# A change to a kernel

A Trainium2 kernel in raw Bass. Each change is traced through the code before it is run; then its result is given, and at the end why.

## The inputs

From the reference program:

~~~python
kernel_name = 'mk_gnn_preln_d2_gnn_r8_076e07'
~~~

The reference program's inputs, by name, type and shape:

~~~text
x: float32 [6250, 256]
src: int32 [100000]
dst: int32 [100000]
edge_type_6: int32 [100000]
node_type_3: int32 [6250]
L0_gnn_Wk: float32 [3, 256, 256]
L0_gnn_bk: float32 [3, 256]
L0_gnn_Wq: float32 [3, 256, 256]
L0_gnn_bq: float32 [3, 256]
L0_gnn_Wv: float32 [3, 256, 256]
L0_gnn_bv: float32 [3, 256]
L0_gnn_Wa: float32 [3, 256, 256]
L0_gnn_ba: float32 [3, 256]
L0_gnn_rel_pri: float32 [6, 4]
L0_gnn_rel_att: float32 [6, 4, 64, 64]
L0_gnn_rel_msg: float32 [6, 4, 64, 64]
L0_gnn_skip: float32 [3]
L0_gnn_ln_g: float32 [3, 256]
L0_gnn_ln_b: float32 [3, 256]
L1_gnn_W: float32 [256, 256]
L1_gnn_att_src: float32 [4, 64]
L1_gnn_att_dst: float32 [4, 64]
L1_gnn_bias: float32 [256]
L1_gnn_gamma: float32 [256]
L1_gnn_beta: float32 [256]
~~~

## The kernel

This version passes the check below. Parts that the changes do not touch are left out, as marked.

~~~python
from contextlib import ExitStack
import concourse.bass as bass
from concourse import mybir
from concourse.alu_op_type import AluOpType as ALU
P = 128
N, D, H, DK, R, T = 6250, 256, 4, 64, 6, 3
E = 100000
NB = -(-N // P)
NP = NB * P
NLAST = N - (NB - 1) * P
SUP = 2 * P
NS = 392
EP = NS * SUP
PADDST = NP - 1
NV = NS + NB - 1
# ... lines 16 to 21 left out
CT = 8
CW = NC // CT
# ... lines 24 to 29 stand in the diff
F32, BF16, I32, I16 = mybir.dt.float32, mybir.dt.bfloat16, mybir.dt.int32, mybir.dt.int16
ACT = mybir.ActivationFunctionType
AX = mybir.AxisListType
ds, ts = bass.ds, bass.ts
# ... lines 34 to 36 left out
        self.engine, self.sem, self.n = engine, sem, 0
# ... lines 38 to 45 left out
    def sem(self, name):
        self.sems.append(self.nc.alloc_semaphore(name))
        return self.sems[-1]
# ... lines 49 to 54 left out
def scratch(nc):
    def d(name, shape, dt=F32):
        return nc.dram_tensor(name, shape, dt, kind="Internal").ap()
    return dict(
# ... lines 59 to 65 stand in the diff
        val=d("val_v", (NC * P, D)),
# ... lines 67 to 84 stand in the diff
            done(nc.gpsimd.iota(c["iota"][:], [[1, P]], base=0, channel_multiplier=0,
                                allow_small_or_imprecise_dtypes=True))
            done(nc.gpsimd.iota(c["piota"][:], [[0, 1]], base=0, channel_multiplier=1,
                                allow_small_or_imprecise_dtypes=True))
            done(nc.gpsimd.iota(c["npiota"][:], [[0, 1]], base=0, channel_multiplier=-1,
                                allow_small_or_imprecise_dtypes=True))
            done(nc.gpsimd.iota(c["pint"][:], [[0, 1]], base=0, channel_multiplier=1))
            done(nc.gpsimd.iota(c["nbeg"][:], [[P, NB]], base=0, channel_multiplier=0,
                                allow_small_or_imprecise_dtypes=True))
# ... lines 94 to 99 stand in the diff
    PC = E // 16
    G = 8
    fields = (("dst_o", dst), ("src_o", src), ("rel_o", etype))
    with Stage(nc) as tmp:
        def sb(name, shape, dt=F32):
            return tmp.enter_context(nc.sbuf_tensor(name, shape, dt))
# ... lines 106 to 115 left out
                def _(pool):
                    nc.gpsimd.memset(nxt[:], N).then_inc(s_z, 1)
# ... lines 118 to 128 left out
                def _(dve):
                    step = Chain(dve, s_st)
                    dve.wait_ge(s_in, 80)
                    step(nc.vector.tensor_tensor(down[:], nxt[:], cur[:, 0], ALU.is_lt))
                    nc.vector.tensor_reduce(total[:], down[:], AX.X, ALU.add).then_inc(s_t, 1)
                    dve.wait_ge(s_p, 1)
                    step(nc.vector.tensor_scalar(flag[:], ps[0:1, 0:1], 1.0, None, ALU.min))
                @block.tensor
                def _(pe):
                    pe.wait_ge(s_t, 1)
                    nc.tensor.matmul(ps[0:1, 0:1], total[:], c["ones"][0:EQ, 0:1], start=True, stop=True).then_inc(s_p, 1)
# ... lines 140 to 142 left out
def rank_edges(nc, dr, dst, fields, cur, EQ, EC, PC, G, tmp):
    def sb(name, shape, dt=F32):
        return tmp.enter_context(nc.sbuf_tensor(name, shape, dt))
# ... lines 146 to 155 left out
    before = sb("o_before", [EQ, PC])
    ids = sb("o_ids", [EQ, G], I32)
    vals = sb("o_vals", [EQ, 3, G], I32)
    s_init, s_in, s_free, s_conv, s_st, s_a, s_b, s_c, s_d, s_rank, s_ids, s_put, s_go = map(tmp.sem, (
        "o_init", "o_piece_in", "o_free", "o_converted", "o_steps", "o_a", "o_b", "o_c", "o_d", "o_rank", "o_ids", "o_put", "o_go"))
    with nc.Block() as block:
        @block.sync
        def _(sp):
            with sp.Fori(0, E // PC) as q:
                sp.wait_ge(s_free, q + 1)
                sp.dma_start(piece[:], dst[ts(q, PC)].rearrange("(o f) -> o f", o=1).to_broadcast([EQ, PC])).then_inc(s_in, 16)
# ... lines 167 to 199 left out
        def _(act):
            act.wait_ge(s_rank, 3 * (E // PC) + 1)
        @block.tensor
        def _(pe):
            pe.wait_ge(s_rank, 3 * (E // PC) + 1)
        @block.gpsimd
        def _(pool):
# ... lines 207 to 211 left out
            with pool.Fori(0, EC // G) as i:
# ... lines 213 to 216 left out
                for k in range(G):
                    for n, (name, _) in enumerate(fields):
                        nc.gpsimd.indirect_dma_start(out=dr[name], out_offset=bass.IndirectOffsetOnAxis(ap=ids[:, k:k + 1], axis=0),
                                                     in_=vals[:, n, k:k + 1], in_offset=None).then_inc(s_put, 16)
                pool.wait_ge(s_put, 16 * 3 * G * (i + 1))
                pool.sem_inc(s_go, 1)
def prepare_edges(nc, ctx, c, dr, src, dst, etype, ntype, x, xs, mv, scale, shift):
    def keep(name, shape, dt=F32):
        return ctx.enter_context(nc.sbuf_tensor(name, shape, dt))
# ... lines 226 to 232 stand in the diff
    with Stage(nc) as tmp:
        def sb(name, shape, dt=F32):
            return tmp.enter_context(nc.sbuf_tensor(name, shape, dt))
        def sem(name):
            return tmp.sem(name)
# ... lines 238 to 246 left out
        std = sb("std_x", [P, NB])
        turn = sb("turn", [P, 1])
        pplus = sb("pplus", [P, 1])
        viota = sb("viota", [P, NV])
# ... lines 251 to 267 left out
        ti = sb("ti", [NB, P], I32)
# ... lines 269 to 280 stand in the diff
            def _(pool):
                init = Chain(pool, s_init)
                init(nc.gpsimd.memset(ei[:, 0], PADDST))
                init(nc.gpsimd.memset(ei[:, 1], 0))
                init(nc.gpsimd.memset(ei[:, 2], 0))
                init(nc.gpsimd.memset(e_prev[:], PADDST))
                init(nc.gpsimd.memset(e_prev[0:1, 0, 0:1], -1))
                init(nc.gpsimd.memset(e_next[:], PADDST))
                init(nc.gpsimd.memset(ti[:], T))
                init(nc.gpsimd.memset(xs[:, NB - 1], 0.0))
                init(nc.gpsimd.iota(viota[:], [[1, NV]], base=0, channel_multiplier=0,
                                    allow_small_or_imprecise_dtypes=True))
                init(nc.gpsimd.iota(viota4[:], [[1, VT]], base=0, channel_multiplier=VT,
                                    allow_small_or_imprecise_dtypes=True))
                init(nc.gpsimd.iota(pplus[:], [[0, 1]], base=1, channel_multiplier=1,
                                    allow_small_or_imprecise_dtypes=True))
                pool.wait_ge(s_rec, 4 * NF * 16)
                pool.wait_ge(s_idx, 1)
                for t in range(VT):
# ... lines 300 to 305 stand in the diff
                sp.wait_ge(s_init, 11)
                for n, a in enumerate(flat):
                    sp.dma_start(ei[:, n, 0:3], a[0:3 * Q * SUP].rearrange("(t q s) -> q t s", t=3, s=SUP)).then_inc(s_dma, 16)
                    sp.dma_start(ei[0:tail, n, 3], a[3 * Q * SUP:full * SUP].rearrange("(q s) -> q s", s=SUP)).then_inc(s_dma, 16)
                    sp.dma_start(ei[tail:tail + 1, n, 3, 0:rest], a[full * SUP:E].rearrange("(q s) -> q s", q=1)).then_inc(s_dma, 16)
# ... lines 311 to 319 left out
                sp.dma_start(ti[NB - 1:NB, 0:NLAST], ntype[(NB - 1) * P:N].rearrange("(b p) -> b p", b=1)).then_inc(s_dma, 16)
# ... lines 321 to 327 left out
                sp.dma_start(dr["typeb"].rearrange("t (b p) -> b t p", p=P), tmh[:]).then_inc(s_ty, 16)
# ... lines 329 to 337 left out
            @block.vector
            def _(dve):
                step = Chain(dve, sem("prep_steps"))
                tt, tsc = nc.vector.tensor_tensor, nc.vector.tensor_scalar
                dve.wait_ge(s_init, 11)
                dve.wait_ge(s_dma, 19 * 16)
                step(nc.vector.tensor_copy(ef[:, :, F_DST], ei[:, 0]))
                step(tsc(ef[:, :, F_KV], ei[:, 1], float(R), None, ALU.mult))
                step(nc.vector.tensor_copy(ef[:, :, F_REL], ei[:, 2]))
# ... lines 347 to 363 left out
                tsc(cmp[0:NB - 1], viota[0:NB - 1], turn[0:NB - 1, 0:1], None, ALU.is_ge).then_inc(s_cmp, 1)
# ... lines 365 to 371 left out
                step(tsc(v["last"][:], lastf[:], c["piota"][:, 0:1], None, ALU.add))
                step(nc.vector.memset(v["same"][:, 0:1], 0.0))
# ... lines 374 to 385 stand in the diff
                    step(tsc(dq[0:NT, t], r[:, t, F_DST], b128[0:NT, t:t + 1], None, ALU.subtract))
                step(tsc(va[0:NT], dq[0:NT], 0.0, None, ALU.is_ge))
# ... lines 388 to 411 left out
                for n in range(8):
# ... lines 413 to 415 left out
                    for q in range(2):
                        src_ = psum[:, 2 * (n % 2) + q, 0:2 * NT].rearrange("p (j i) -> p j i", j=2)
                        ins = nc.vector.tensor_copy(o[:, 2 * k + q], src_)
# ... lines 419 to 427 stand in the diff
            @block.scalar
# ... lines 429 to 434 stand in the diff
                pe.wait_ge(s_cnt, 1)
                mm(psum[0:NB - 1, 0, 0:1], below[:, 0:NB - 1], c["ones"][0:Q, 0:1], start=True, stop=True).then_inc(s_ps, 1)
                pe.wait_ge(s_cmp, 1)
                mm(psum[:, 1, 0:NV], c["ones"][0:NB - 1, :], cmp[0:NB - 1, :], start=True, stop=True)
                for t in range(VT):
# ... lines 440 to 445 stand in the diff
                        pe.wait_ge(s_cp, n - 1)
# ... lines 447 to 451 left out
                            ins = nc.tensor.transpose(psum[:, 2 * (n % 2) + q, j * NT:(j + 1) * NT], a, c["ident"][0:NT, 0:NT])
                    ins.then_inc(s_tr, 1)
                pe.wait_ge(s_cp, 8)
                for t in range(T):
# ... lines 456 to 497 stand in the diff
            def place(n):
                return n, n % 4, n // 4
            for n in range(-1, LO):
                step(lambda d: place(n + d))
# ... lines 502 to 518 stand in the diff
                    for g in range(2):
                        for u in range(2):
                            sp.dma_start(rel[u * DK:(u + 1) * DK, n, g], w[:, 2 * g + u].rearrange("r d e -> d r e")).then_inc(w_in, 16)
# ... lines 522 to 655 stand in the diff
                        pe.wait_ge(kvT_done, b)
                    for n in range(4):
                        ins = nc.tensor.transpose(psU[:, n * P:(n + 1) * P], kv[:, n * P:(n + 1) * P], c["ident"][:])
                    ins.then_inc(tr2, 1)
                def relations(b, m, q):
                    pe.wait_ge(kvT_done, b + 1)
# ... lines 662 to 674 left out
                def step(at):
                    if blk(at(1)[0]):
                        turn(*at(1))
                    if blk(at(0)[0]):
                        product(*at(0))
                    if blk(at(-1)[0]):
                        relations(*at(-1))
# ... lines 682 to 693 stand in the diff
    with Stage(nc) as tmp:
        def sb(name, shape, dt=F32):
            return tmp.enter_context(nc.sbuf_tensor(f"{name}{L}", shape, dt))
        def sem(name):
            return tmp.sem(f"{name}{L}")
# ... lines 699 to 705 left out
        stage = sb("stage_att", [CW, 2, H, P])
        psB = tmp.enter_context(nc.psum_tensor(f"psB{L}", [P, 2, 512], F32))
# ... lines 708 to 714 left out
        wr = [sem("awr0_"), sem("awr1_")]
        NX = CT * (1 + (L == 1))
        with nc.Block() as block:
            @block.gpsimd
            def _(pool):
                for i in range(NI):
                    for g in range(SLOTS // GS):
                        pool.wait_ge(used, i * SLOTS + (g + 1) * GS)
                        pool.wait_ge(kept[g], 16 * (i + 1))
                        for k in range(g * GS, (g + 1) * GS):
                            nc.gpsimd.indirect_dma_start(
                                out=rows[:, k], out_offset=None, in_=table,
                                in_offset=bass.IndirectOffsetOnAxis(ap=index[:, i * SLOTS + k:i * SLOTS + k + 1], axis=0)).then_inc(got[k], 16)
            @block.sync
            def _(sp):
# ... lines 730 to 737 left out
                for n in range(NX):
                    a = dr["att"] if n < CT else dr["self_"]
                    sp.wait_ge(tr_out, n + 1)
                    sp.dma_start(a.rearrange("h (t c p) -> t c h p", t=CT, p=P)[n % CT], stage[:, n % 2]).then_inc(wr[n % 2], 16)
                for s in kept:
                    sp.wait_ge(s, 16 * (NI + 1))
                for s in wr:
                    sp.wait_ge(s, 16 * (NX // 2))
# ... lines 746 to 751 stand in the diff
                        pe.load(regs[u:u + 4], v["blk"][0:1, ds(i * (SLOTS // 2) + u, 4)])
                    blk = [pe.snap(r, min_val=0, max_val=NB - 1) for r in regs]
# ... lines 754 to 774 left out
                        ins = nc.tensor.transpose(psX[0:CW, n % 2, h * P:(h + 1) * P], a[:, h, n % CT * CW:(n % CT + 1) * CW], c["ident"][:])
# ... lines 776 to 834 left out
        def sb(name, shape, dt=F32):
            return tmp.enter_context(nc.sbuf_tensor(name, shape, dt))
        def sem(name):
            return tmp.sem(name)
# ... lines 839 to 857 left out
            def _(sp):
                for h in range(H):
                    sp.dma_start(rel[h * GR:(h + 1) * GR], dr["rel"].rearrange("(g s) -> g s", s=SL)).then_inc(f_in, 16)
                sp.dma_start(att[:], dr["att"].rearrange(view, g=GR)).then_inc(f_in, 16)
                run_flags(nc, dr, sp, a_in, ((fi, "first"), (la, "last")))
                sp.wait_ge(s_w, 1)
                sp.dma_start(dr["w0"].rearrange(view, g=GR), att[:]).then_inc(s_out, 16)
                sp.wait_ge(s_out, 16)
# ... lines 866 to 888 left out
            def _(pool):
                nc.gpsimd.memset(sel[:], 0.0).then_inc(s_set, 1)
# ... lines 891 to 893 left out
                nc.tensor.transpose(psF[0:1, 0:P], edge[:, 0, 0:1], c["ident"][:])
                nc.tensor.transpose(psF[0:1, P:2 * P], edge[:, 0, 1:2], c["ident"][:]).then_inc(f_turn, 1)
# ... lines 896 to 900 left out
                        ins = nc.tensor.transpose(psE[0:1, n % 2, k * P:(k + 1) * P], edge[:, n % 2, k:k + 1], c["ident"][:])
# ... lines 902 to 999 left out
    width = D + nh
    V8 = SLOTS // 2
    with Stage(nc) as tmp:
        def sb(name, shape, dt=F32):
            return tmp.enter_context(nc.sbuf_tensor(f"{name}{L}", shape, dt))
        def sem(name):
            return tmp.sem(f"{name}{L}")
# ... lines 1007 to 1014 left out
        w_in = [sem("w_in0_"), sem("w_in1_")]
        loaded = [sem(f"loaded{g}_") for g in range(4)]
        wv_done = [sem("wv_even_"), sem("wv_odd_")]
        w_tr, w_out, ww_done, hot_done, m_done, run_done, kept = map(sem, (
            "w_tr", "w_out", "ww_done", "vhot_done", "m_done", "run_done", "sum_kept"))
# ... lines 1020 to 1068 left out
            def _(pool):
                pool.sem_inc(wv_done[1], NG // 2)
                pool.wait_ge(w_out, CT)
                with pool.Fori(0, NI) as i:
                    for g in range(1, NG, 2):
                        weigh(pool, nc.gpsimd, i, g)
# ... lines 1075 to 1082 left out
                        ins = nc.tensor.transpose(psW[:, t % 2, h * P:h * P + CW], win[:, t % 2, h], c["ident"][0:CW, 0:CW])
# ... lines 1084 to 1116 left out
                        nc.vector.tensor_tensor(hot[:, g * GS:(g + 1) * GS], c["iota"][:].unsqueeze(1).to_broadcast([P, GS, P]),
                                                v["dr"][:, ts(i * NG + g, GS)].unsqueeze(2).to_broadcast([P, GS, P]),
                                                ALU.is_equal).then_inc(hot_done, 1)
# ... lines 1120 to 1132 left out
    K3 = 64 + T
    with Stage(nc) as tmp:
        def sb(name, shape, dt=F32):
            return tmp.enter_context(nc.sbuf_tensor(name, shape, dt))
        def sem(name):
            return tmp.sem(name)
# ... lines 1139 to 1142 left out
        raw = sb("l_raw", [96, 3 * D])
        rest = sb("l_rest", [96, 3 * D])
        mid = sb("l_mid", [96, 3 * D], BF16)
        gb = sb("l_gb", [96, 3 * D], BF16)
        kinds = sb("l_kinds", [96, NB, P], BF16)
# ... lines 1148 to 1151 left out
        hT = sb("l_hT", [P, 2, 2 * P])
# ... lines 1153 to 1163 left out
        node = sb("node", [P, NB, 2 * H])
        score = sb("l_score", [P, NB, 2 * H])
        part = sb("nodepart", [P, NB, SPL, 2 * H], BF16)
        psA, psB, psC, psT, psU, psP = (tmp.enter_context(nc.psum_tensor(n, [P, 512], F32))
                                        for n in ("l_psA", "l_psB", "l_psC", "l_psT", "l_psU", "l_psP"))
        zero, w_in, gt, pre, wt, wt_out, watt, watt_out, ready = map(sem, (
            "l_zero", "l_w_in", "l_gate", "l_pre", "l_wt", "l_wto", "l_watt", "l_watto", "l_ready"))
        copied, turned = sem("l_copied"), sem("l_turned")
        tr, hT_done, a_done, b_done, c_done, mix, sq1, scaled, x_done = map(sem, (
            "l_tr", "l_hTd", "l_a", "l_b", "l_c", "l_mix", "l_sq1", "l_scaled", "l_x"))
# ... lines 1174 to 1177 left out
        LO, HI = 5, 47
        def blk(b):
            return 0 <= b < NB if isinstance(b, int) else True
        def later(b):
            return b > 0 if isinstance(b, int) else True
# ... lines 1183 to 1210 left out
                def store(b, par):
                    sp.wait_ge(out_done, b + 1)
                    sp.dma_start(dr["x1t"][ts(b, P), :], out[:, par]).then_inc(kept[par], 16)
# ... lines 1214 to 1226 left out
                def copy(b, q):
                    if later(b) and later(b - 1):
                        pool.wait_ge(tr, b - 1)
                    nc.gpsimd.tensor_copy(msg[:, q], row(acc, b)).then_inc(copied, 1)
# ... lines 1231 to 1299 left out
                        ins = nc.tensor.transpose(o_[:, u * P:(u + 1) * P], w[:, u, g * P:(g + 1) * P], c["ident"][:])
# ... lines 1301 to 1311 left out
                        ins = nc.tensor.transpose(psT[:, g * P:(g + 1) * P], msg[:, q, g * P:(g + 1) * P], c["ident"][:])
# ... lines 1313 to 1350 left out
                            ins = nc.tensor.transpose(psU[:, g * P:(g + 1) * P], h1[:, q, g * P:(g + 1) * P], c["ident"][:])
# ... lines 1352 to 1471 left out
SPL = 3
def attend_layer1(nc, c, dr, v):
    with Stage(nc) as tmp:
        def sb(name, shape, dt=F32):
            return tmp.enter_context(nc.sbuf_tensor(name, shape, dt))
        def sem(name):
            return tmp.sem(name)
# ... lines 1479 to 1497 left out
        base = sb("g_base", [P, MSG])
# ... lines 1499 to 1512 left out
        init, hotT_done, dst_done, z_done, zt_done, fw_done, bw_done, row_done = map(sem, (
            "g_init", "g_hotT_d", "g_dst", "g_zd", "g_zt", "g_fwd", "g_bwd", "g_row"))
# ... lines 1515 to 1839 left out
        def sb(name, shape, dt=F32):
            return tmp.enter_context(nc.sbuf_tensor(name, shape, dt))
        def sem(name):
            return tmp.sem(name)
# ... lines 1844 to 1854 left out
        shift = sb("fshift", [P, D])
# ... lines 1856 to 1859 left out
        w_in, first, own_w, t1_done, h_done, start_sum, mid, sums, sq_done, sq_sum, root_in, root, ready = map(sem, (
            "f_w_in", "f_first", "f_own", "f_t1", "f_h", "f_start_sum", "f_mid", "f_sums", "f_sq", "f_sq_sum", "f_root_in", "f_root", "f_ready"))
# ... lines 1862 to 1870 left out
            def _(pool):
                for b in range(NB):
                    nc.gpsimd.indirect_dma_start(
                        out=acc[:, b], out_offset=None, in_=dr["sums"],
                        in_offset=bass.IndirectOffsetOnAxis(ap=v["last"][:, b:b + 1], axis=0)).then_inc(acc_in[b // G7], 16)
            @block.sync
            def _(sp):
                def load(b):
                    if b >= 2:
                        sp.wait_ge(t1_done, b - 1)
                    sp.dma_start(xw[:, b % 2], dr["x1t"][b * G7 * P:(b + 1) * G7 * P, 0:D].rearrange("(k p) d -> p k d", p=P)).then_inc(x_in[b % 2], 16)
# ... lines 1882 to 1927 left out
                        ins = nc.tensor.matmul(psS[:, bank, 0:D], c["ones"][0:n], source(k, n),
                                               start=start and k == 0, stop=stop and k == G7 - 1, skip_group_check=True)
# ... lines 1930 to 2016 left out
def program(nc, out, a):
# ... lines 2018 to 2025 stand in the diff
        mv = sb("mv", [P, NB, 2])
        scale = sb("scale", [P, NB])
# ... lines 2028 to 2035 stand in the diff
            node_layer(nc, c, dr, v, xs, acc, scale, shift, a)
# ... lines 2037 to 2052 left out
~~~

## The check

Each version is built for the chip and then run in the instruction-level simulator with its race detector on. The run must end, and the outputs must be finite and agree with the reference within bounds. A version can fail by a data race, a semaphore race, a deadlock, NaN or inf, wrong values, a read of memory that it has not written, or a refusal by the build. The simulator fills memory that was never written with NaN and refuses most reads of bytes that still belong to an earlier tile. The race detector takes semaphore waits and drains, with what follows from them, as order. Queue order serves between TensorE's matmuls and transposes, except in the row-tile case below; on another engine it does not order a compute instruction's write after an earlier compute instruction's read, whatever the distance. It also counts as data races, when nothing orders them, two engines on one PSUM bank and 32-partition quadrant, reads included; two matmuls from different row tiles of one tiling mode into one bank and quadrant; and two Pool instructions in which different Q7 cores both read or both write the same 16 partitions, the cores being counted from each operand's start partition. A wait on an engine's compute instruction covers its earlier compute instructions. Most reads of SBUF or PSUM bytes last written under another tensor's name are refused, padding included.

## Change 1, to the kernel above

~~~diff
--- before.py
+++ after.py
@@ -24,6 +24,9 @@
 ROW1 = D + H
 MSG = D + 2 * H
 BIG = 1e30
+SB = 51
+HROW = D + 4
+HB = 6
 EPS = 1e-5
 SLOPE = 0.2
 assert NV % VT == 0 and LV % GR == 0 and NC % CT == 0 and EP >= E + 1 and NS % 4 == 0
@@ -59,7 +62,7 @@
         dst_o=d("dst_o", (E, 1), I32), src_o=d("src_o", (E, 1), I32), rel_o=d("rel_o", (E, 1), I32),
         rec=d("rec", (NS, NF * SUP)),
         typerow=d("typerow", (T, NP)), typeb=d("typeb", (T, NP), BF16),
-        kv=d("kv", (NP * R, 2 * D)),
+        kv=d("kv", ((NP + P) * R, 2 * D)), q=d("q_v", (NP + P, D)), hsort=d("hsort", (SB * P, HROW)),
         rel=d("rel_v", (LV,), BF16), first=d("first_v", (LV,), BF16), last=d("last_v", (LV,), BF16),
         att=d("att_v", (H, LV)), w0=d("w0_v", (H, LV)),
         ends=d("ends_v", (2, NC)), flags=d("flags_v", (4, LV), BF16),
@@ -67,18 +70,21 @@
         x1t=d("x1t", (NP, ROW1)),
         drow=d("drow_v", (LV,), BF16), nodeb=d("nodeb", (NB, P, 3 * 2 * H), BF16), sums=d("sums_v", (NV * P, MSG)),
     )
-def consts(nc, ctx):
+def consts(nc, ctx, dr):
     def sb(name, shape, dt=F32):
         return ctx.enter_context(nc.sbuf_tensor(name, shape, dt))
     c = dict(ident=sb("ident", [P, P]), identb=sb("identb", [P, P], BF16), ones=sb("ones", [P, P]),
              iota=sb("iota", [P, P]), piota=sb("piota", [P, 1]), npiota=sb("npiota", [P, 1]),
              one=sb("one", [P, 1]), pint=sb("pint", [P, 1], I32), eps=sb("eps", [P, 1]),
-             nbeg=sb("nbeg", [P, NB]))
+             nbeg=sb("nbeg", [P, NB]), blank=sb("blank", [P, HROW]), blank_in=nc.alloc_semaphore("blank_in"))
     sem = nc.alloc_semaphore("const_done")
     with nc.Block() as block:
         @block.gpsimd
         def _(pool):
             done = Chain(pool, sem)
+            done(nc.gpsimd.memset(c["blank"][:], 0.0))
+            done(nc.gpsimd.iota(c["blank"][:, D:D + 1], [[0, 1]], base=NP, channel_multiplier=1,
+                                allow_small_or_imprecise_dtypes=True))
             done(nc.gpsimd.memset(c["ones"][:], 1.0))
             done(nc.gpsimd.memset(c["one"][:], 1.0))
             done(nc.gpsimd.memset(c["eps"][:], EPS))
@@ -94,6 +100,10 @@
             done(nc.gpsimd.affine_select(out=c["ident"][:], in_=c["ones"][:], compare_op=ALU.is_equal, fill=0.0,
                                          base=0, pattern=[[-1, P]], channel_multiplier=1))
             done(nc.gpsimd.tensor_copy(c["identb"][:], c["ident"][:]))
+        @block.sync
+        def _(sp):
+            sp.wait_ge(sem, 2)
+            sp.dma_start(dr["hsort"].rearrange("(s p) d -> p s d", p=P), c["blank"][:].unsqueeze(1).to_broadcast([P, SB, HROW])).then_inc(c["blank_in"], 16)
     return c
 def order_edges(nc, c, dr, src, dst, etype):
     EQ, EC = 125, E // 125
@@ -226,7 +236,7 @@
     v = dict(dr=keep("dr", [P, NC]), kvi=keep("kvi", [P, NC], I32), srci=keep("srci", [P, NC], I32),
              same=keep("same", [P, NV]), blk=keep("blk", [1, NV], I32), drrow=keep("drrow", [P, VT, SUP], BF16),
              types=keep("types", [P, NB, T]), firstc=keep("firstc", [P, NC]),
-             last=keep("lastvisit", [P, NB], I32))
+             last=keep("lastvisit", [P, NB], I32), styp=keep("styp", [1, SB], I32))
     Q = NS // 4
     full, rest = divmod(E, SUP)
     tail = full - 3 * Q
@@ -269,12 +279,25 @@
         tf = sb("tf", [NB, P])
         tm = sb("tm", [NB, T, P])
         tmh = sb("tmh", [NB, T, P], BF16)
+        count = sb("tcount", [NB, T, P])
+        whole = sb("twhole", [NB, T])
+        lower = sb("tlower", [NB, NB])
+        over = sb("tover", [NB, T, NB])
+        blocks = sb("tblocks", [NB, T])
+        end = sb("tend", [NB, 2])
+        offset = sb("toffset", [NB, T])
+        pos = sb("tpos", [NB, P])
+        posi = sb("tposi", [P, NB], I32)
+        skind = sb("tskind", [1, 2, SB])
+        hrow = sb("hrow", [P, HB, HROW])
         psum = tmp.enter_context(nc.psum_tensor("ps_prep", [P, 4, 512], F32))
         s_init, s_dma, s_vec, s_rec, s_cnt, s_ps, s_idx = map(sem, ("prep_init", "prep_load", "prep_vec", "prep_rec",
                                                                    "prep_cnt", "prep_ps", "prep_idx"))
         s_got, s_wr, s_tr, s_cp, s_ty = map(sem, ("prep_got", "prep_wr", "prep_tr", "prep_cp", "prep_ty"))
         s_cmp, s_flag = sem("prep_cmp"), sem("prep_flag")
         x_in, s_bn, s_ag, s_sq = map(sem, ("prep_x_in", "prep_bn", "prep_ag", "prep_sq"))
+        s_type, s_place, s_norm, h_set = map(sem, ("prep_type", "prep_place", "prep_norm", "prep_h_set"))
+        h_put = [sem(f"prep_h_put{k}") for k in range(HB)]
         flat = [dst, src, etype]
         with nc.Block() as block:
             @block.gpsimd
@@ -300,6 +323,14 @@
                     nc.gpsimd.indirect_dma_start(
                         out=rv[0:NT, t].rearrange("p f s -> p (f s)"), out_offset=None, in_=dr["rec"],
                         in_offset=bass.IndirectOffsetOnAxis(ap=cvi[0:NT, t:t + 1], axis=0)).then_inc(s_got, 16)
+                pool.wait_ge(c["blank_in"], 16)
+                for b in range(NB):
+                    n = NLAST if b == NB - 1 else P
+                    pool.wait_ge(h_set, b + 1)
+                    nc.gpsimd.indirect_dma_start(out=dr["hsort"], out_offset=bass.IndirectOffsetOnAxis(ap=posi[0:n, b:b + 1], axis=0),
+                                                 in_=hrow[0:n, b % HB], in_offset=None).then_inc(h_put[b % HB], 16)
+                for k in range(HB):
+                    pool.wait_ge(h_put[k], 16 * len(range(k, NB, HB)))
                 pool.wait_ge(s_got, 64)
             @block.sync
             def _(sp):
@@ -374,12 +405,36 @@
                 step(tt(v["same"][:, 1:NV], bfull[:, 1:NV], bfull[:, 0:NV - 1], ALU.is_equal))
                 step(nc.vector.tensor_copy(v["blk"][:], bfull[0:1, :]))
                 step(tsc(b128[0:NT], bvt[0:NT], float(P), None, ALU.mult))
+                for t in range(T):
+                    step(nc.vector.tensor_tensor_scan(count[:, t], c["ones"][0:NB], tm[:, t], 0.0, ALU.mult, ALU.add))
+                step(tsc(lower[:], c["iota"][0:NB, 0:NB], c["piota"][0:NB, 0:1], None, ALU.is_gt))
+                nc.vector.tensor_copy(whole[:], count[:, :, P - 1]).then_inc(s_type, 1)
+                dve.wait_ge(s_place, 1)
+                step(tt(over[:], psum[0:NB, 0, 64:64 + T].unsqueeze(2).to_broadcast([NB, T, NB]),
+                        c["nbeg"][0:NB].unsqueeze(1).to_broadcast([NB, T, NB]), ALU.is_gt))
+                step(nc.vector.tensor_reduce(blocks[:], over[:], AX.X, ALU.add))
+                step(nc.vector.tensor_copy(end[:, 0:1], blocks[:, 0:1]))
+                step(tt(end[:, 1:2], blocks[:, 0:1], blocks[:, 1:2], ALU.add))
+                step(tsc(offset[:], psum[0:NB, 0, 32:32 + T], 1.0, None, ALU.subtract))
+                step(nc.vector.scalar_tensor_tensor(out=offset[:, 1:T], in0=end[:], scalar=float(P), in1=offset[:, 1:T], op0=ALU.mult, op1=ALU.add))
+                for t in range(T):
+                    step(nc.vector.scalar_tensor_tensor(out=count[:, t], in0=count[:, t], scalar=offset[:, t:t + 1], in1=tm[:, t], op0=ALU.add, op1=ALU.mult))
+                step(tt(pos[:], count[:, 0], count[:, 1], ALU.add))
+                tt(pos[:], pos[:], count[:, 2], ALU.add).then_inc(s_type, 1)
+                step(tsc(skind[:, 0], viota[0:1, 0:SB], end[0:1, 0:1], None, ALU.is_ge))
+                step(nc.vector.scalar_tensor_tensor(out=skind[:, 1], in0=viota[0:1, 0:SB], scalar=end[0:1, 1:2], in1=skind[:, 0], op0=ALU.is_ge, op1=ALU.add))
+                step(nc.vector.tensor_copy(v["styp"][:], skind[:, 1]))
+                dve.wait_ge(s_place, 2)
+                nc.vector.tensor_copy(posi[:], psum[:, 0, P:P + NB]).then_inc(s_norm, 1)
                 dve.wait_ge(x_in, 32)
                 for b in range(NB):
                     nc.vector.bn_stats(stats[:, b], xs[:, b]).then_inc(s_bn, 1)
                 dve.wait_ge(s_bn, NB)
                 for b in range(NB):
                     nc.vector.bn_aggr(mv[:, b], stats[:, b]).then_inc(s_ag, 1)
+                dve.wait_ge(s_sq, 1)
+                step(nc.vector.reciprocal(scale[:], std[:]))
+                nc.vector.scalar_tensor_tensor(out=shift[:], in0=mv[:, :, 0], scalar=-1.0, in1=scale[:], op0=ALU.mult, op1=ALU.mult).then_inc(s_norm, 1)
                 dve.wait_ge(s_got, 64)
                 r = rv[0:NT]
                 for t in range(VT):
@@ -419,9 +474,6 @@
                         if q == 0:
                             step(ins)
                     ins.then_inc(s_cp, 1)
-                dve.wait_ge(s_sq, 1)
-                step(nc.vector.reciprocal(scale[:], std[:]))
-                step(nc.vector.scalar_tensor_tensor(out=shift[:], in0=mv[:, :, 0], scalar=-1.0, in1=scale[:], op0=ALU.mult, op1=ALU.mult))
                 dve.wait_ge(s_tr, 9)
                 step(nc.vector.tensor_copy(v["types"][:].rearrange("p b t -> p t b"),
                                            psum[:, 0, 0:T * NB].rearrange("p (t b) -> p t b", t=T)))
@@ -429,6 +481,13 @@
             def _(act):
                 act.wait_ge(s_ag, NB)
                 nc.scalar.activation(std[:], mv[:, :, 1], ACT.Sqrt, bias=c["eps"][:, 0:1]).then_inc(s_sq, 1)
+                act.wait_ge(s_norm, 2)
+                for b in range(NB):
+                    k = b % HB
+                    if b >= HB:
+                        act.wait_ge(h_put[k], 16 * (b // HB))
+                    nc.scalar.activation(hrow[:, k, D:D + 1], c["piota"][:], ACT.Copy, bias=float(b * P))
+                    nc.scalar.activation(hrow[:, k, 0:D], xs[:, b], ACT.Relu, bias=shift[:, b:b + 1], scale=scale[:, b:b + 1]).then_inc(h_set, 1)
             @block.tensor
             def _(pe):
                 mm = nc.tensor.matmul
@@ -440,6 +499,11 @@
                     mm(psum[0:NT, 2, t:t + 1], cmp[0:NB - 1, t::VT], c["ones"][0:NB - 1, 0:1], start=True, stop=True)
                 ins = mm(psum[:, 3, 0:NB - 1], turn[0:NB - 1, 0:1].to_broadcast([NB - 1, P]), c["ident"][0:NB - 1, 0:NB - 1], start=True, stop=True)
                 ins.then_inc(s_ps, 1)
+                pe.wait_ge(s_type, 1)
+                mm(psum[0:NB, 0, 32:32 + T], lower[:], whole[:], start=True, stop=True)
+                mm(psum[0:NB, 0, 64:64 + T], c["ones"][0:NB, 0:NB], whole[:], start=True, stop=True).then_inc(s_place, 1)
+                pe.wait_ge(s_type, 2)
+                nc.tensor.transpose(psum[:, 0, P:P + NB], pos[:], c["ident"][0:NB, 0:NB]).then_inc(s_place, 1)
                 pe.wait_ge(s_vec, 2)
                 for n in range(8):
                     if n >= 2:
@@ -456,42 +520,44 @@
                     ins = nc.tensor.transpose(psum[:, 0, t * NB:(t + 1) * NB], tm[:, t], c["ident"][0:NB, 0:NB])
                 ins.then_inc(s_tr, 1)
     return v
-def project(nc, c, dr, v, xs, qs, scale, shift, a):
-    K3 = 64 + T
+def project(nc, c, dr, v, qs, q_back, a):
+    K3 = 65
+    W = 2 * D
     with Stage(nc) as tmp:
         def sb(name, shape, dt=F32):
             return tmp.enter_context(nc.sbuf_tensor(name, shape, dt))
         def sem(name):
             return tmp.sem(name)
-        wkv = sb("wkv", [P, 2, T, 2 * D])
+        wkv = sb("wkv", [P, 2, T, W])
         wq = sb("wq", [P, 2, T, D])
         rel = sb("relw", [P, 2, 2, R, DK])
         pri = sb("pri", [P, R, H])
-        raw = sb("braw", [96, 3 * D])
-        left = sb("bleft", [96, 3 * D])
-        mid = sb("bmid", [96, 3 * D], BF16)
-        bias = sb("bias", [96, 3 * D], BF16)
-        kinds = sb("pkinds", [96, NB, P], BF16)
-        pick = sb("pick", [P, 4, T, P], BF16)
-        h = sb("h0", [P, 2, D])
-        hT = sb("hT", [P, 2, T, 2, P])
-        kv = sb("kvrow", [P, 2 * D])
+        raw = sb("braw", [96, T, 3 * D])
+        mid = sb("bmid", [96, T, 3 * D], BF16)
+        bias = sb("bias", [96, T, 3 * D], BF16)
+        onesb = sb("pj_onesb", [P, P], BF16)
+        hs = sb("hs", [P, 4, HROW])
+        ids = sb("pj_ids", [P, 4], I32)
+        hT = sb("hT", [P, 2, 2 * P])
+        kv = sb("kvrow", [P, W])
         kvT = sb("kvT", [P, 2, 4, P])
-        stage = sb("stage", [P, 2, 2, R, D])
+        qrow = sb("qrow", [P, 2, D])
+        stage = sb("stage", [P, 2, R, 2, D])
         psT = tmp.enter_context(nc.psum_tensor("psT", [P, 512], F32))
         psKV = tmp.enter_context(nc.psum_tensor("psKV", [P, 512], F32))
         psQ = tmp.enter_context(nc.psum_tensor("psQ", [P, 512], F32))
         psU = tmp.enter_context(nc.psum_tensor("psU", [P, 512], F32))
         psR = tmp.enter_context(nc.psum_tensor("psR", [P, 4, 512], F32))
-        zero, w_in, ready, h_done, tr, hT_done, m_done, q_out, kv_out, tr2, kvT_done = map(sem, (
-            "pj_zero", "pj_w_in", "pj_ready", "pj_h", "pj_tr", "pj_hT", "pj_m", "pj_q", "pj_kv", "pj_tr2", "pj_kvT"))
-        p_in = [sem(f"pj_pick{k}") for k in range(4)]
+        zero, w_in, ready, tr, hT_done, m_done, q_out, kv_out, tr2, kvT_done, id_done = map(sem, (
+            "pj_zero", "pj_w_in", "pj_ready", "pj_tr", "pj_hT", "pj_m", "pj_q", "pj_kv", "pj_tr2", "pj_kvT", "pj_id"))
+        h_in = [sem(f"pj_h{k}") for k in range(4)]
         rel_done = [sem(f"pj_rel{k}") for k in range(8)]
         rel_out = [sem(f"pj_out{k}") for k in range(8)]
-        wr = [[sem(f"pj_wr{par}{n}") for n in range(2)] for par in range(2)]
-        LO, HI = 3, 43
+        kv_put = [sem("pj_kv_put0"), sem("pj_kv_put1")]
+        q_put = [sem("pj_q_put0"), sem("pj_q_put1")]
+        LO, HI = 3, 47
         def blk(b):
-            return 0 <= b < NB if isinstance(b, int) else True
+            return 0 <= b < SB if isinstance(b, int) else True
         def later(b, n=1):
             return b >= n if isinstance(b, int) else True
         def sweep(engine, step):
@@ -502,17 +568,29 @@
             with engine.Fori(0, (HI - LO) // 4) as t:
                 for k in range(4):
                     step(lambda d: (t * 4 + (LO + k + d), (LO + k + d) % 4, t + (LO + k + d) // 4))
-            for n in range(HI, NB + 1):
+            for n in range(HI, SB + 1):
                 step(lambda d: place(n + d))
         with nc.Block() as block:
             @block.gpsimd
             def _(pool):
                 nc.gpsimd.memset(raw[:], 0.0).then_inc(zero, 1)
-                nc.gpsimd.memset(kinds[:], 0.0).then_inc(zero, 1)
+                nc.gpsimd.memset(qs[:, NB - 1], 0.0).then_inc(zero, 1)
+                for b in range(SB):
+                    m = b % 4
+                    where = bass.IndirectOffsetOnAxis(ap=ids[:, m:m + 1], axis=0)
+                    pool.wait_ge(id_done, b + 1)
+                    pool.wait_ge(q_out, b + 1)
+                    nc.gpsimd.indirect_dma_start(out=dr["q"], out_offset=where, in_=qrow[:, b % 2], in_offset=None).then_inc(q_put[b % 2], 16)
+                    for k in range(8):
+                        pool.wait_ge(rel_out[k], b + 1)
+                    nc.gpsimd.indirect_dma_start(out=dr["kv"].rearrange("(n r) d -> n (r d)", r=R), out_offset=where,
+                                                 in_=stage[:, b % 2].rearrange("p r n d -> p (r n d)"), in_offset=None).then_inc(kv_put[b % 2], 16)
+                for n in range(2):
+                    pool.wait_ge(kv_put[n], 16 * ((SB + 1 - n) // 2))
             @block.sync
             def _(sp):
                 for t in range(T):
-                    for o, w in ((wkv[:, :, t, 0:D], a['L0_gnn_Wk']), (wkv[:, :, t, D:2 * D], a['L0_gnn_Wv']), (wq[:, :, t], a['L0_gnn_Wq'])):
+                    for o, w in ((wkv[:, :, t, 0:D], a['L0_gnn_Wk']), (wkv[:, :, t, D:W], a['L0_gnn_Wv']), (wq[:, :, t], a['L0_gnn_Wq'])):
                         sp.dma_start(o, w[t].rearrange("(g p) d -> p g d", p=P)).then_inc(w_in, 16)
                 sp.dma_start(pri[:].rearrange("p r h -> p (r h)"), a['L0_gnn_rel_pri'].rearrange("(o r) h -> o (r h)", o=1).to_broadcast([P, R * H])).then_inc(w_in, 16)
                 for n, w in enumerate((a['L0_gnn_rel_att'], a['L0_gnn_rel_msg'])):
@@ -522,134 +600,133 @@
                 sp.wait_ge(zero, 2)
                 for s in range(SPL):
                     for n, t in enumerate((a['L0_gnn_bk'], a['L0_gnn_bv'], a['L0_gnn_bq'])):
-                        sp.dma_start(raw[32 * s:32 * s + T, n * D:(n + 1) * D], t).then_inc(w_in, 16)
-                    sp.dma_start(kinds[32 * s:32 * s + T], dr["typeb"].rearrange("t (b p) -> t b p", p=P)).then_inc(w_in, 16)
-                def masks(b, m, q):
+                        sp.dma_start(raw[32 * s:32 * s + 1, :, n * D:(n + 1) * D], t.rearrange("(o t) d -> o t d", o=1)).then_inc(w_in, 16)
+                def rows_in(b, m, q):
                     if later(b, 4):
-                        sp.wait_ge(hT_done, b - 3)
-                    sp.dma_start(pick[:, m], dr["typeb"].rearrange("t (b p) -> b t p", p=P)[ds(b, 1)].to_broadcast([P, T, P])).then_inc(p_in[m], 16)
-                def store(b, m, q):
-                    for n in range(2):
-                        for k in range(4):
-                            sp.wait_ge(rel_out[4 * n + k], b + 1)
-                        sp.dma_start(dr["kv"].rearrange("(b p r) d -> b p r d", p=P, r=R)[ds(b, 1), :, :, n * D:(n + 1) * D]
-                                     .rearrange("o p r d -> (o p) r d"), stage[:, m % 2, n]).then_inc(wr[m % 2][n], 16)
+                        sp.wait_ge(tr, b - 3)
+                        sp.wait_ge(id_done, b - 3)
+                    sp.dma_start(hs[:, m], dr["hsort"].rearrange("(s p) d -> s p d", p=P)[ds(b, 1)].rearrange("o p d -> (o p) d")).then_inc(h_in[m], 16)
                 def step(at):
                     if blk(at(3)[0]):
-                        masks(*at(3))
-                    if blk(at(-1)[0]):
-                        store(*at(-1))
+                        rows_in(*at(3))
                 for n in range(2):
-                    masks(n, n, 0)
+                    rows_in(n, n, 0)
                 sweep(sp, step)
                 for n in range(2):
-                    sp.wait_ge(wr[0][n], 16 * (NB // 2 + 1))
-                    sp.wait_ge(wr[1][n], 16 * (NB // 2))
+                    sp.wait_ge(q_put[n], 16 * ((SB + 1 - n) // 2))
+                sp.dma_start(qs[:, 0:NB - 1], dr["q"][0:(NB - 1) * P].rearrange("(b p) d -> p b d", p=P)).then_inc(q_back, 16)
+                sp.dma_start(qs[0:NLAST, NB - 1], dr["q"][(NB - 1) * P:N]).then_inc(q_back, 16)
             @block.scalar
             def _(act):
                 def hidden(b, m, q):
+                    act.wait_ge(tr, b + 1)
                     if later(b, 2):
-                        act.wait_ge(tr, b - 1)
-                    nc.scalar.activation(h[:, m % 2], xs[:, ds(b, 1)].rearrange("p o d -> p (o d)"), ACT.Relu,
-                                         bias=shift[:, ds(b, 1)], scale=scale[:, ds(b, 1)]).then_inc(h_done, 1)
+                        act.wait_ge(m_done, b - 1)
+                    nc.scalar.copy(hT[:, m % 2], psT[:, 0:2 * P]).then_inc(hT_done, 1)
                 def rows(b, m, q):
                     act.wait_ge(m_done, b + 1)
                     if later(b):
                         act.wait_ge(tr2, b)
                     nc.scalar.copy(kv[:], psKV[:]).then_inc(kv_out, 1)
                 def relations(b, m, q):
+                    if later(b, 2):
+                        act.wait_ge(kv_put[m % 2], (q * 2 + m // 2) * 16)
                     for n in range(2):
-                        if later(b, 2):
-                            act.wait_ge(wr[m % 2][n], (q * 2 + m // 2) * 16)
                         for g in range(2):
                             k = 4 * n + 2 * g + 1
                             act.wait_ge(rel_done[k], b + 1)
-                            nc.scalar.copy(stage[:, m % 2, n, :, (2 * g + 1) * DK:(2 * g + 2) * DK],
+                            nc.scalar.copy(stage[:, m % 2, :, n, (2 * g + 1) * DK:(2 * g + 2) * DK],
                                            psR[:, k % 4, 0:R * DK].rearrange("p (r e) -> p r e", r=R)).then_inc(rel_out[k], 1)
                 def step(at):
-                    if blk(at(2)[0]):
-                        hidden(*at(2))
+                    if blk(at(1)[0]):
+                        hidden(*at(1))
                     if blk(at(0)[0]):
                         rows(*at(0))
                     if blk(at(-1)[0]):
                         relations(*at(-1))
-                for n in range(1):
-                    hidden(n, n, 0)
                 sweep(act, step)
             @block.vector
             def _(dve):
                 begin = Chain(dve, sem("pj_begin"))
                 tt = nc.vector.tensor_tensor
-                dve.wait_ge(w_in, 16 * (9 + 1 + 8 + 4 * SPL))
+                begin(nc.vector.memset(onesb[:], 1.0))
+                dve.wait_ge(w_in, 16 * (9 + 1 + 8 + 3 * SPL))
                 begin(nc.vector.tensor_scalar(pri[:], pri[:], float(DK) ** -0.5, None, ALU.mult))
                 for g in range(2):
                     for u in range(2):
                         w = rel[u * DK:(u + 1) * DK, 0, g]
                         begin(tt(w, w, pri[u * DK:(u + 1) * DK, :, 2 * g + u].unsqueeze(2).to_broadcast([DK, R, DK]), ALU.mult))
                 begin(nc.vector.tensor_copy(bias[:], raw[:]))
-                begin(tt(left[:], raw[:], bias[:], ALU.subtract))
-                begin(nc.vector.tensor_copy(mid[:], left[:]))
-                begin(nc.vector.tensor_copy(bias[32:64], left[32:64]))
-                begin(tt(left[:], left[:], mid[:], ALU.subtract))
-                nc.vector.tensor_copy(bias[64:96], left[64:96]).then_inc(ready, 1)
-                def masked(b, m, q):
-                    dve.wait_ge(tr, b + 1)
-                    dve.wait_ge(p_in[m], 16 * (q + 1))
-                    if later(b, 2):
-                        dve.wait_ge(m_done, b - 1)
-                    src = psT[:, 0:2 * P].rearrange("p (g n) -> p g n", g=2)
-                    for t in range(T):
-                        ins = tt(hT[:, m % 2, t], src, pick[:, m, t].unsqueeze(1).to_broadcast([P, 2, P]), ALU.mult)
-                    ins.then_inc(hT_done, 1)
+                begin(tt(raw[:], raw[:], bias[:], ALU.subtract))
+                begin(nc.vector.tensor_copy(mid[:], raw[:]))
+                begin(nc.vector.tensor_copy(bias[32:64], raw[32:64]))
+                begin(tt(raw[:], raw[:], mid[:], ALU.subtract))
+                nc.vector.tensor_copy(bias[64:96], raw[64:96]).then_inc(ready, 1)
+                def places(b, m, q):
+                    dve.wait_ge(h_in[m], 16 * (q + 1))
+                    if later(b, 4):
+                        dve.wait_ge(q_put[m % 2], (q * 2 + (m // 2 - 1)) * 16)
+                        dve.wait_ge(kv_put[m % 2], (q * 2 + (m // 2 - 1)) * 16)
+                    nc.vector.tensor_copy(ids[:, m:m + 1], hs[:, m, D:D + 1]).then_inc(id_done, 1)
                 def queries(b, m, q):
                     dve.wait_ge(m_done, b + 1)
-                    nc.vector.tensor_copy(qs[:, ds(b, 1)].rearrange("p o d -> p (o d)"), psQ[:, 0:D]).then_inc(q_out, 1)
+                    if later(b, 2):
+                        dve.wait_ge(q_put[m % 2], (q * 2 + m // 2) * 16)
+                    nc.vector.tensor_copy(qrow[:, m % 2], psQ[:, 0:D]).then_inc(q_out, 1)
                 def turned(b, m, q):
                     dve.wait_ge(tr2, b + 1)
                     if later(b, 2):
                         dve.wait_ge(rel_done[7], b - 1)
                     nc.vector.tensor_copy(kvT[:, m % 2].rearrange("p n q -> p (n q)"), psU[:]).then_inc(kvT_done, 1)
                 def relations(b, m, q):
+                    if later(b, 2):
+                        dve.wait_ge(kv_put[m % 2], (q * 2 + m // 2) * 16)
                     for n in range(2):
-                        if later(b, 2):
-                            dve.wait_ge(wr[m % 2][n], (q * 2 + m // 2) * 16)
                         for g in range(2):
                             k = 4 * n + 2 * g
                             dve.wait_ge(rel_done[k], b + 1)
-                            nc.vector.tensor_copy(stage[:, m % 2, n, :, 2 * g * DK:(2 * g + 1) * DK],
+                            nc.vector.tensor_copy(stage[:, m % 2, :, n, 2 * g * DK:(2 * g + 1) * DK],
                                                   psR[:, k % 4, 0:R * DK].rearrange("p (r e) -> p r e", r=R)).then_inc(rel_out[k], 1)
                 def step(at):
-                    if blk(at(1)[0]):
-                        masked(*at(1))
                     if blk(at(0)[0]):
                         queries(*at(0))
                     if blk(at(-1)[0]):
                         relations(*at(-1))
                     if blk(at(0)[0]):
                         turned(*at(0))
+                    if blk(at(2)[0]):
+                        places(*at(2))
+                places(0, 0, 0)
                 sweep(dve, step)
             @block.tensor
             def _(pe):
                 mm = nc.tensor.matmul
+                regs = [pe.alloc_register(f"kind{k}") for k in range(4)]
                 def turn(b, m, q):
-                    pe.wait_ge(h_done, b + 1)
+                    pe.wait_ge(h_in[m], 16 * (q + 1))
                     if later(b):
                         pe.wait_ge(hT_done, b)
                     for g in range(2):
-                        ins = nc.tensor.transpose(psT[:, g * P:(g + 1) * P], h[:, m % 2, g * P:(g + 1) * P], c["ident"][:])
+                        ins = nc.tensor.transpose(psT[:, g * P:(g + 1) * P], hs[:, m, g * P:(g + 1) * P], c["ident"][:])
                     ins.then_inc(tr, 1)
                 def product(b, m, q):
+                    if isinstance(b, int):
+                        kind = pe.value_load(v["styp"][0:1, b:b + 1], min_val=0, max_val=T - 1)
+                    else:
+                        if m == LO % 4:
+                            pe.load(regs, v["styp"][0:1, ds(b, 4)])
+                        kind = pe.snap(regs[(m - LO) % 4], min_val=0, max_val=T - 1)
                     pe.wait_ge(hT_done, b + 1)
                     if later(b):
                         pe.wait_ge(kv_out, b)
                         pe.wait_ge(q_out, b)
-                    for t in range(T):
-                        for g in range(2):
-                            mm(psKV[:], hT[:, m % 2, t, g], wkv[:, g, t], start=(t == 0 and g == 0), stop=False)
-                            mm(psQ[:, 0:D], hT[:, m % 2, t, g], wq[:, g, t], start=(t == 0 and g == 0), stop=False)
-                    kind = kinds[0:K3, ds(b, 1)].rearrange("k o p -> k (o p)")
-                    mm(psKV[:], kind, bias[0:K3, 0:2 * D], start=False, stop=True)
-                    mm(psQ[:, 0:D], kind, bias[0:K3, 2 * D:3 * D], start=False, stop=True).then_inc(m_done, 1)
+                    def of_kind(w, lo, hi):
+                        return w[:, ds(kind, 1), lo:hi].rearrange("p o d -> p (o d)")
+                    for g in range(2):
+                        mm(psKV[:], hT[:, m % 2, g * P:(g + 1) * P], of_kind(wkv[:, g], 0, W), start=(g == 0), stop=False)
+                        mm(psQ[:, 0:D], hT[:, m % 2, g * P:(g + 1) * P], of_kind(wq[:, g], 0, D), start=(g == 0), stop=False)
+                    mm(psKV[:], onesb[0:K3], of_kind(bias[0:K3], 0, W), start=False, stop=True)
+                    mm(psQ[:, 0:D], onesb[0:K3], of_kind(bias[0:K3], W, W + D), start=False, stop=True).then_inc(m_done, 1)
                 def turn_rows(b, m, q):
                     pe.wait_ge(kv_out, b + 1)
                     if later(b):
@@ -682,12 +759,12 @@
                     if blk(at(0)[0]):
                         turn_rows(*at(0))
                 pe.wait_ge(ready, 1)
-                pe.wait_ge(w_in, 16 * (9 + 1 + 8 + 4 * SPL))
+                pe.wait_ge(w_in, 16 * (9 + 1 + 8 + 3 * SPL))
                 sweep(pe, step)
 GS = 4
 SLOTS = 4 * GS
 NI = NC // SLOTS
-def edge_scores(nc, c, dr, v, layer, table, index, node, width):
+def edge_scores(nc, c, dr, v, layer, table, index, node, width, node_in):
     L = layer
     vcol = D if L == 0 else 0
     cols = D if L == 0 else 2 * H
@@ -746,6 +823,7 @@
             @block.tensor
             def _(pe):
                 pe.sem_inc(dst_done, 4)
+                pe.wait_ge(node_in, 32)
                 regs = [pe.alloc_register(f"eblk{t}") for t in range(SLOTS // 2)]
                 with pe.Fori(0, NI) as i:
                     for u in range(0, SLOTS // 2, 4):
@@ -2018,8 +2096,8 @@
     with ExitStack() as ctx:
         def sb(name, shape, dt=F32):
             return ctx.enter_context(nc.sbuf_tensor(name, shape, dt))
-        c = consts(nc, ctx)
         dr = scratch(nc)
+        c = consts(nc, ctx, dr)
         order_edges(nc, c, dr, a['src'], a['dst'], a['edge_type_6'])
         src, dst, etype = (dr[n].rearrange("e o -> (e o)") for n in ("src_o", "dst_o", "rel_o"))
         xs = sb("xs", [P, NB, D])
@@ -2028,8 +2106,9 @@
         shift = sb("shift", [P, NB])
         v = prepare_edges(nc, ctx, c, dr, src, dst, etype, a['node_type_3'], a['x'], xs, mv, scale, shift)
         with nc.sbuf_tensor("qs", [P, NB, D], F32) as qs:
-            project(nc, c, dr, v, xs, qs, scale, shift, a)
-            edge_scores(nc, c, dr, v, 0, dr["kv"], v["kvi"], qs, 2 * D)
+            q_back = nc.alloc_semaphore("q_back")
+            project(nc, c, dr, v, qs, q_back, a)
+            edge_scores(nc, c, dr, v, 0, dr["kv"], v["kvi"], qs, 2 * D, q_back)
         softmax_by_relation(nc, c, dr)
         with nc.sbuf_tensor("acc", [P, NB, MSG], F32) as acc:
             sum_messages(nc, c, dr, v, 0, dr["w0"], H, acc)
~~~

### Trace

1. Hunks in order.
- Constants: `SB = 51`, `HROW = D + 4` = 260, `HB = 6`.
- `scratch`: `kv` grows to (NP+P)*R rows; new DRAM `q` and `hsort` [6528, 260].
- `consts`: new `blank` [P, 260], semaphore `blank_in`, a sync DMA filling `hsort`.
- `prepare_edges` tensors: `styp`, `count`, `whole`, `lower`, `over`, `blocks`, `end`, `offset`, `pos`, `posi`, `skind`, `hrow` [P, 6, 260]; semaphores `s_type`, `s_place`, `s_norm`, `h_set`, six `h_put`.
- Pool: scatter of `hrow` into `hsort`. DVE: sort positions, block kinds, `scale`/`shift` moved earlier. ACT: fills `hrow`. PE: two matmuls and one transpose in PSUM bank 0.
- `project`: rebuilt over 51 sorted blocks, with `hs`, `ids`, `qrow`, `stage` and scatters into `q` and `kv`; weights picked by a register.
- `edge_scores`: PE waits `node_in` 32. `program`: `scratch` before `consts`, `q_back` allocated.

2. Is SB large enough? Three kinds give at most floor((6250 + 3*127)/128) = floor(6631/128) = 51 blocks. The largest position is below 51*128 = 6528, the row count of `hsort`. Closed.

3. Is `hsort` initialised before the scatter? Pool does `memset(c["blank"][:], 0.0)`, then the `iota` into column D (base NP), both through `done`. Sync waits `sem` 2 and copies all 260 columns, 51 times. Pool later does `pool.wait_ge(c["blank_in"], 16)` before its first scatter; the Trainium skill's DMA page says the full 16 means that all data has landed. Unfilled slots carry ids 6272 to 6399, inside NP+P = 6400 rows. Closed for `hsort`, and `blank` is written in every column.

4. Are the positions right? `lower[p, f]` = f > p, so the matmul into columns 32:35 gives an exclusive prefix over node blocks; columns 64:67 give totals. `over` counts b with total > 128b, which is the ceiling of total/128. `end` is (blocks0, blocks0+blocks1). `offset[:, 1:T]` gains 128*`end`, and one is subtracted because `count` is inclusive. Multiplying by `tm` and summing over three kinds gives the position. The last block has n = NLAST = 106, so padding nodes with position 0 are not scattered. `tm` is computed in lines left out; its use here matches its use in the final transposes.

5. Does bank 0 conflict? PE writes columns 32:35 and 64:67 after `s_type` 1 and signals `s_place` 1; DVE reads them only after that. The PE transpose to columns 128:177 waits `s_type` 2, attached to the last `pos` add, which follows the PSUM reads in `over` and `offset`. DVE reads columns 128:177 after `s_place` 2. The next PE write to bank 0 waits `s_vec` 2, whose increment is left out; the transposes it guards use data from after `s_got` 64, later in DVE order than the `posi` copy. Nothing printed breaks this.

6. Do the norm values reach ACT? `s_sq` 1 precedes `reciprocal`, which is chained, and the `shift` instruction raises `s_norm` to 2; the `posi` copy gave the first increment, on the same engine. ACT waits `s_norm` 2, so `scale`, `shift` and, through `h_set`, `posi` are ready for Pool. The chain has no cycle: DVE reaches `s_norm` without needing Pool's scatter, and Pool issues its gathers before it waits `h_set`.

7. Is slot reuse of `hrow` ordered? At b = 6, k = 0, ACT waits `h_put[0]` 16, the completion of block 0's scatter. At b = 48, k = 0, it waits 128 = 16*8, blocks 0, 6, ..., 42. Final waits use len(range(k, 49, 6)): 9 for k = 0, 8 for the others. The counts agree.

8. Who writes each byte of `hrow` before the scatter reads it? ACT writes `hrow[:, k, D:D+1]` (column 256) and `hrow[:, k, 0:D]` (columns 0 to 255). Pool's DMA has `in_=hrow[0:n, b % HB]`, which is all 260 columns, 1040 bytes per partition. Columns 257, 258 and 259 remain. `hrow` is new in this change, so every line that names it is in the diff: the allocation, the scatter, and the two activations. The Pool `init` list has no memset of it, and `s_init` still stands at 11 (eight memsets and three iotas). So 12 bytes per partition and slot have no writer under that name. At b = 0 the scatter reads `hrow[0:128, 0, 257:260]` unwritten.

9. Could the zeros in `blank` cover this? They fill the destination `hsort`, not the source `hrow`. The DMA moves the source row whole and would overwrite the zeros with whatever lies in `hrow`. That is either never-written fill (NaN) or bytes of a tensor of `order_edges`, whose stage ended and whose SBUF space is free for reuse. The check refuses most reads of either kind, padding included. That the three columns are never used (`hs[:, m, 0:256]` is transposed and column D becomes `ids`) does not alter the fact that the DMA reads them.

10. Does something in `project` fail sooner? It runs in a later block, so after the scatter. Briefly: `kv_put[m % 2]` waits 16*(b//2), matching the scatters of parity b up to b-2; `places` waits 16*(b//2 - 1), those up to b-4, which guards `ids` slot m. PE at block LO = 3 loads four kinds from `ds(b, 4)`; the loop covers 3 to 46 in whole fours. Bias rows 0, 32 and 64 meet `onesb[0:65]`, other rows are zero from the memset of `raw`. Final `q_put` counts are 26 and 25, sum 51. `w_in` is 9+1+8+9 = 27 increments of 16.

11. Does the build refuse first? `project` loses `kinds` (12544 bytes) and `pick` (3072) and gains less than that; in `prepare_edges` the growth is around 10 KiB, and the full total cannot be formed. The `Copy` activation has an immediate bias; the operands of the new DVE instructions have at most one PSUM tensor. No refusal shows in the printed lines.

12. Weighing: steps 2 to 7 and 10 to 11 found nothing that fails. Step 8 is certain on every schedule and comes at the first scatter, b = 0: the indirect DMA reads columns 257 to 259 of `hrow`, which no instruction writes. The forecast is a refused read of unwritten or foreign bytes. Were the read tolerated, those columns would stay out of every result.

Verdict before the run: it reads memory that it has not written, or goes out of bounds (chance of passing: 6 in 100).

### Result

The version read memory that it had not written, or went out of bounds.

~~~text
RuntimeError: Attempt to read data for sbuf tensor hrow (id: 93) accessed memory that's partially uninitialized
~~~

## Trying a fix

Step 8 found this fault. The message's tensor `hrow` is the scatter source whose columns 257 to 259 have no writer; "partially uninitialized" fits 257 written columns of 260. Widening the id write to `D:HROW` fills every slot under its existing waits, with no new semaphore count.

~~~diff
--- before.py
+++ after.py
@@ -487,5 +487,5 @@
                     if b >= HB:
                         act.wait_ge(h_put[k], 16 * (b // HB))
-                    nc.scalar.activation(hrow[:, k, D:D + 1], c["piota"][:], ACT.Copy, bias=float(b * P))
+                    nc.scalar.activation(hrow[:, k, D:HROW], c["piota"][:].to_broadcast([P, HROW - D]), ACT.Copy, bias=float(b * P))
                     nc.scalar.activation(hrow[:, k, 0:D], xs[:, b], ACT.Relu, bias=shift[:, b:b + 1], scale=scale[:, b:b + 1]).then_inc(h_set, 1)
             @block.tensor
~~~

The two activations now write columns 0 to 259 of each slot, and `h_set` on the second covers both. The broadcast input has the form already used with `turn`; column `D` keeps its id and the other three stay unused. No count or allocation moves. The remaining risk is `project`, which the failed run never reached: blank slots share rows 6272 to 6399 across blocks, so two scatters could meet there unordered if blank slots fall in neighbouring blocks. Chance of passing: 78 in 100.

The patched version passed the check.

The pass confirms that widening the id write removes the unwritten read, and that `project` behind it holds in the simulator for these inputs; the patched version was not run on a chip. It cures the fault: every byte of the source row is written, with no wait added. Occupied rows of `hsort` carry the id in three padding columns in place of zeros. Setting `HROW = D + 1`, untested, would remove that padding.

## Why change 1 failed

The rule is the check's: most reads of unwritten bytes are refused, padding included. A scatter such as this one reads every byte that its source access pattern names, whether or not a later instruction uses it. Before the change there was no `hrow` and no scatter into `hsort`, so no row with unused columns was moved here.

On a chip (not run) only the checker objects to this read: the stray columns land in `hsort` and `hs`, where the code uses only columns 0 to 255 and D.

The trace in hindsight. Step 8 decided it, and step 9 rightly ruled out `blank` as cover. One clause of step 11 is false: it says `project` loses `kinds` and `pick` "and gains less than that". Those two are 15616 bytes per partition, while the gains are 18768 (`raw` 6144, `mid` 3072, `bias` 3072, `onesb` 256, `hs` 4160, `qrow` 2048, `ids` 16). The stage shrinks, by 6064, only once `left`, `h` and the smaller `hT` are counted. Step 4 rested on `tm` and step 5 on the `s_vec` increment, both left out. Step 10 passed over the ids that blank slots of different blocks share, so two scatters can name one row. The first result settled that the program built; the pass of the patched version settles that nothing behind the read, `project` included, fails the check with these inputs.

To carry over. When a change adds a tile, compare the bytes that its writers cover with the bytes that each DMA or instruction reads, padding included; zeros in the destination do not cover the source.
